# Rework of the hand-over from the shared FFN to the first expert steps: first sorted-row loads moved to the sync queue, the last low-part chunks of expert 0 moved to Pool, expert weight loads counted on one set of semaphores

A Trainium2 kernel in raw Bass, reviewed for correctness before it was run.

## The reference

~~~python
import numpy as np
import jax
import jax.numpy as jnp
def _softmax(x, axis=-1):
    return jax.nn.softmax(x, axis=axis)
def _gelu(x):
    return jax.nn.gelu(x, approximate=True)
def _silu(x):
    return jax.nn.silu(x)
def _sigmoid(x):
    return jax.nn.sigmoid(x)
def _layernorm(x, axis=-1, eps=1e-05):
    m = jnp.mean(x, axis=axis, keepdims=True)
    v = jnp.var(x, axis=axis, keepdims=True)
    return (x - m) / jnp.sqrt(v + eps)
def _scatter_add(tgt, idx, src, axis=0):
    return tgt.at[idx].add(src)
def _segment_sum(src, seg, n):
    return jax.ops.segment_sum(src, seg, n)
kernel_name = 'mk_adj_ffn_d1_adj_r2_495cfe'
def setup_inputs(seed: int=0):
    np.random.seed(seed)
    _w = jnp.asarray
    def _rec_inputs():
        import jax
        import jax.numpy as jnp
        _gk = jax.random.key(seed)
        x = 4.136e-05 + 0.9999 * jax.random.normal(jax.random.fold_in(_gk, 1), (2048, 256), jnp.float32)
        _a = jax.random.bernoulli(jax.random.fold_in(_gk, 2), 0.00195312, (2048, 2048))
        _a = jnp.logical_or(_a, jnp.swapaxes(_a, -1, -2))
        _af = _a.astype(jnp.float32)
        adj = _af
        return (x, adj)
    x, adj = _rec_inputs()
    def _L0_gnn_setup():
        import jax, jax.numpy as jnp
        import numpy as np
        N = 8192
        D_IN = 256
        D_OUT = 256
        AVG_DEG = 32.0
        key = jax.random.key(seed)
        k1, k2, k3, k4 = jax.random.split(key, 4)
        p = AVG_DEG / N
        adjacency = (jax.random.uniform(k1, (N, N)) < p).astype(jnp.float32)
        adjacency = jnp.maximum(adjacency, adjacency.T)
        node_degree = jnp.sum(adjacency, axis=1, keepdims=True) + 1.0
        x = jax.random.normal(k2, (N, D_IN), dtype=jnp.float32)
        W = jax.random.normal(k3, (D_IN, D_OUT), dtype=jnp.float32) * (1.0 / np.sqrt(D_IN))
        b = jax.random.normal(k4, (D_OUT,), dtype=jnp.float32) * 0.01
        return {'x': x, 'adjacency': adjacency, 'node_degree': node_degree, 'W': W, 'b': b}
    _L0_gnn_all = _L0_gnn_setup()
    _L0_gnn_in = {k: v for k, v in _L0_gnn_all.items() if k in ('W', 'b')}
    del _L0_gnn_all
    def _L0_ffn_setup():
        import jax, jax.numpy as jnp
        import numpy as np
        E = 8
        K = 1
        D = 256
        I = 1024
        B, T = (2, 1024)
        key = jax.random.key(seed)
        ks = jax.random.split(key, 7)
        s = 0.02
        x = jax.random.normal(ks[0], (B, T, D), jnp.float32)
        gate_w = jax.random.normal(ks[1], (E, D), jnp.float32) * s
        w1 = jax.random.normal(ks[2], (E, I, D), jnp.float32) * s
        w2 = jax.random.normal(ks[3], (E, D, I), jnp.float32) * s
        w3 = jax.random.normal(ks[4], (E, I, D), jnp.float32) * s
        sw1 = jax.random.normal(ks[5], (I, D), jnp.float32) * s
        sw2 = jax.random.normal(ks[6], (D, I), jnp.float32) * s
        return {'x': x, 'gate_w': gate_w, 'w1': w1, 'w2': w2, 'w3': w3, 'sw1': sw1, 'sw2': sw2}
    _L0_ffn_all = _L0_ffn_setup()
    _L0_ffn_in = {k: v for k, v in _L0_ffn_all.items() if k in ('gate_w', 'w1', 'w2', 'w3', 'sw1', 'sw2')}
    del _L0_ffn_all
    return {'x': x, 'adj': adj, 'L0_gnn_W': _L0_gnn_in['W'], 'L0_gnn_b': _L0_gnn_in['b'], 'L0_ffn_gate_w': _L0_ffn_in['gate_w'], 'L0_ffn_w1': _L0_ffn_in['w1'], 'L0_ffn_w2': _L0_ffn_in['w2'], 'L0_ffn_w3': _L0_ffn_in['w3'], 'L0_ffn_sw1': _L0_ffn_in['sw1'], 'L0_ffn_sw2': _L0_ffn_in['sw2']}
def reference(x, adj, L0_gnn_W, L0_gnn_b, L0_ffn_gate_w, L0_ffn_w1, L0_ffn_w2, L0_ffn_w3, L0_ffn_sw1, L0_ffn_sw2):
    import jax
    import jax.numpy as jnp
    def _L0_gnn_ref(x, adjacency, node_degree, W, b):
        import jax, jax.numpy as jnp
        import numpy as np
        N = 8192
        D_IN = 256
        D_OUT = 256
        AVG_DEG = 32.0
        n = adjacency.shape[0]
        a_hat = adjacency + jnp.eye(n, dtype=adjacency.dtype)
        dinv = jax.lax.rsqrt(node_degree)
        a_norm = dinv * a_hat * dinv
        pooled = a_norm @ x + x
        return jax.nn.relu(pooled @ W + b)
    def _L0_ffn_ref(x, gate_w, w1, w2, w3, sw1, sw2):
        import jax, jax.numpy as jnp
        import numpy as np
        E = 8
        K = 1
        D = 256
        I = 1024
        B, T = (2, 1024)
        xf = x.reshape(-1, D)
        logits = xf @ gate_w.T
        wts, idx = jax.lax.top_k(logits, K)
        wts = jax.nn.softmax(wts, axis=-1)
        comb = jnp.einsum('nke,nk->ne', jax.nn.one_hot(idx, E, dtype=xf.dtype), wts)
        h = jax.nn.silu(jnp.einsum('nd,eid->nei', xf, w1)) * jnp.einsum('nd,eid->nei', xf, w3)
        y = jnp.einsum('nei,edi->nd', h * comb[:, :, None], w2)
        y = y + jax.nn.gelu(xf @ sw1.T, approximate=False) @ sw2.T
        return y.reshape(x.shape)
    deg = jnp.maximum((adj != 0).astype(jnp.float32).sum(-1), 1.0)
    x = x + _L0_gnn_ref(_layernorm(x, axis=-1), adj, deg[..., None], L0_gnn_W, L0_gnn_b)
    x = x + _L0_ffn_ref(_layernorm(x, axis=-1)[None], L0_ffn_gate_w, L0_ffn_w1, L0_ffn_w2, L0_ffn_w3, L0_ffn_sw1, L0_ffn_sw2)[0]
    return x
_drawn_inputs = setup_inputs
def setup_inputs(seed=0):
    import zlib
    import numpy as np
    out = dict(_drawn_inputs(seed))
    spreads = {}
    factors = {'L0_gnn_b': 8.0}
    for name, (base, spread) in spreads.items():
        noise = np.random.default_rng([zlib.crc32(name.encode()), seed]).standard_normal(out[name].shape)
        drawn = base * np.exp(spread * noise) if base else spread * noise
        out[name] = jnp.asarray(drawn.astype(out[name].dtype))
    for name, factor in factors.items():
        out[name] = (out[name] * factor).astype(out[name].dtype)
    return out
~~~

## The kernel before

This version passed the check below.

Parts that the change does not touch are left out, as marked.

~~~python
from contextlib import ExitStack
import concourse.bass as bass
from concourse import mybir
F32 = mybir.dt.float32
F32R = mybir.dt.float32r
BF16 = mybir.dt.bfloat16
I32 = mybir.dt.int32
U32 = mybir.dt.uint32
ALU = mybir.AluOpType
ACT = mybir.ActivationFunctionType
AX_X = mybir.AxisListType.X
P = 128
BANK = 512
EPS = 1e-5
def gnn_moe(nc, x_in, adj_t, w_in, b_in, gate_t, experts, sw1_t, sw2_t, out):
    N, D = x_in.shape
    E = gate_t.shape[1]
    I = sw1_t.shape[1]
    NT = N // P
    KD = D // P
    NI = I // P
    QT = BANK // P
    NQ = NT // QT
    CJ = 2
    NC = NT // CJ
    RAW = 4
    TURN = NT - 4
    AR = 4
    HALF = 2 * P
    NB = 2 * NQ * NI
    STEPS = NT + E - 1
    WCOL = experts.shape[2]
    W2AT = 2 * KD * I
    EC = 12
    ECW = WCOL // EC
    ER = 4
    EP = [0, W2AT // 4, W2AT, WCOL]
    EUP = W2AT // ECW
    IH = I // BANK
    assert KD == 2 and IH == 2 and NT == NQ * QT and RAW % 2 == 0 and NC % RAW == 0
    ROW = D + 2
    REGION = N + P
    SPARE = E * REGION
    sorted_x = nc.dram_tensor("sorted_x", (SPARE + P, ROW), F32, kind="Internal").ap()
    XR = 4
    base = (nc.sbuf_base + 31) // 32 * 32
    top = [base]
    size = {F32: 4, F32R: 4, BF16: 2, I32: 4, U32: 4}
    def place(name, shape, dtype, at=None):
        n = size[dtype]
        for k in shape[1:]:
            n *= k
        n = (n + 31) // 32 * 32
        where = top if at is None else at
        t = nc.alloc_sbuf_tensor_at(name, shape, dtype, offset=where[0])
        where[0] += n
# ... lines 57 to 68 left out
    gel_lo = place("gel_lo", [P, 2, HALF], F32R)
    xs = place("xs", [P, XR, ROW], F32)
    pad_row = place("pad_row", [P, ROW], F32)
    xsT_hi = place("xsT_hi", [P, KD, P], F32R)
# ... lines 73 to 106 left out
    fill_row = place("fill_row", [P, E], I32)
    step_row = place("step_row", [P, STEPS], I32)
    step_at = place("step_at", [P, STEPS], F32)
    pos = place("pos", [P, NT], U32)
# ... lines 111 to 119 left out
    sw1_lo = place("sw1_lo", [P, KD, I], F32R)
    sw2_r = place("sw2_r", [P, NI, 2, D], F32R)
    sil = place("sil", [P, I], F32, sw_at)
    hid = place("hid", [P, I], F32, sw_at)
    hidT_hi = place("hidT_hi", [P, NI, P], F32R, sw_at)
    hidT_lo = place("hidT_lo", [P, NI, P], F32R, sw_at)
    assert sw_at[0] <= top[0]
    eraw = place("eraw", [P, ER, ECW], F32)
    front = [top[0]]
    ering = place("ering", [P, 2, 2, WCOL], F32R)
# ... lines 130 to 133 left out
    sw1_raw = place("sw1_raw", [P, KD, I], F32, front)
    sw2_raw = place("sw2_raw", [P, NI, D], F32, front)
    w_raw = place("w_raw", [P, KD, D], F32, front)
    w_hi = place("w_hi", [P, KD, D], F32R, front)
    w_lo = place("w_lo", [P, KD, D], F32R, front)
    bias = place("bias", [P, D], F32, front)
    agg_at = [front[0]]
    xnT_hi = place("xnT_hi", [P, 2, KD, P], F32R, front)
    xnT_lo = place("xnT_lo", [P, 2, KD, P], F32R, front)
    agg = place("agg", [P, QT, D], F32, agg_at)
    count = place("count", [P, 2, CJ, BANK], BF16, front)
    assert front[0] <= top[0], (front[0], top[0])
    LAST = (NQ - 2) * 2 * NI
    EARLY_RANKS_AT, STD_AT, THIRD_RANKS_AT, XF_AT, GATE_AT, RANKS_AT = 3, 6, 7, 8, 11, 14
    LATE_TANH_AT = 14
    DVE_AT, LOAD_AT, ROWS_AT = 26, 26, 29
    EARLY, MORE = 4, 8
    with ExitStack() as ctx:
        bank = [ctx.enter_context(nc.psum_tensor(f"bank{i}", [P, BANK], F32)) for i in range(8)]
        def xf_bank(q, b):
            return bank[(0 if q == NQ - 1 else 4) + b]
        def logit_bank(q, b):
            return bank[(0 if q == NQ - 1 else 6) + b]
        def shared_bank(hq, k):
            return bank[(6 if hq % 2 else 2) + k]
        def sem(name):
            return ctx.enter_context(nc.semaphore(name))
        x_loaded = [sem(f"x_loaded{g}") for g in range(NQ)]
        bias_loaded = sem("bias_loaded")
        w_loaded = sem("w_loaded")
        shared_loaded = sem("shared_loaded")
        gate_loaded = sem("gate_loaded")
        adj_loaded = [sem(f"adj_loaded{r}") for r in range(RAW)]
# ... lines 167 to 197 left out
        sh_ps = sem("sh_ps")
        sh_gelu = sem("sh_gelu")
        sh_hi = sem("sh_hi")
        sh_lo = sem("sh_lo")
        sh_used = sem("sh_used")
        sh_free = sem("sh_free")
        hot_ok = sem("hot_ok")
        rank_ps = sem("rank_ps")
        routed = sem("routed")
        z_top_ok = sem("z_top_ok")
        tanh_ok = sem("tanh_ok")
        pos_ok = sem("pos_ok")
        counted = sem("counted")
        scattered = sem("scattered")
        filled = sem("filled")
        ehi_first = [sem(f"ehi_first{h}") for h in range(3)]
        ehi_loaded = [sem(f"ehi_loaded{h}") for h in range(3)]
        eraw_loaded = [sem(f"eraw_loaded{s}") for s in range(ER)]
        elo_ok = sem("elo_ok")
        xs_loaded = [sem(f"xs_loaded{s}") for s in range(XR)]
        xsT_ps = sem("xsT_ps")
        xsT_hi_ok = sem("xsT_hi_ok")
        xsT_lo_ok = sem("xsT_lo_ok")
        up_ps = sem("up_ps")
        silu_ok = sem("silu_ok")
        hid_ok = sem("hid_ok")
        hidT_ps = sem("hidT_ps")
        hidT_hi_ok = sem("hidT_hi_ok")
        hidT_lo_ok = sem("hidT_lo_ok")
        steps_done = sem("steps_done")
        y_copied = sem("y_copied")
# ... lines 229 to 245 left out
        @block.sync
        def _(sp):
            def rows_of_x(g):
                sp.dma_start(resid[:, g * QT:(g + 1) * QT, :],
                             x_in[g * QT * P:(g + 1) * QT * P, :].rearrange("(t p) d -> p t d", p=P)
                             ).then_inc(x_loaded[g], 16)
            def chunk(q, c, n):
                if n is not None:
                    sp.wait_ge(adj_lo_ok, (n - RAW + 1) * CJ)
                    sp.wait_ge(adj_counted, (n - RAW + 1) * CJ)
                src = adj_t[c * CJ * P:(c + 1) * CJ * P, bass.ds(q * BANK, BANK)]
                sp.dma_start(araw[:, c % RAW, :, :], src.rearrange("(j p) i -> p j i", p=P)
                             ).then_inc(adj_loaded[c % RAW], 16)
            rows_of_x(0)
            for c in range(NC):
                if c + 1 < NQ:
                    rows_of_x(c + 1)
                chunk(0, c, c if c >= RAW else None)
            with sp.Fori(1, NQ) as q:
                for c in range(NC):
                    chunk(q, c, q * NC + c)
            for e in range(E):
                for c in range(EC):
                    n = e * EC + c
                    if n == MORE:
                        sp.wait_ge(counted, 1)
                        for a in range(E):
                            row = sp.value_load(fill_row[0:1, a:a + 1], min_val=0, max_val=SPARE - P)
                            sp.dma_start(sorted_x[bass.ds(row, P), :], pad_row[:]).then_inc(filled, 16)
                    if n >= ER:
                        sp.wait_ge(elo_ok, n - ER + 1)
                    sp.dma_start(eraw[:, c % ER, :], experts[e, :, c * ECW:(c + 1) * ECW]
                                 ).then_inc(eraw_loaded[c % ER], 16)
        @block.gpsimd
        def _(pool):
            selfs = [0]
            def then_wait(ins):
                selfs[0] += 1
                ins.then_inc(pool_self, 1)
                pool.wait_ge(pool_self, selfs[0])
            then_wait(pool.memset(ident[:], 0.0))
            pool.affine_select(out=ident[:], in_=ident[:], compare_op=ALU.not_equal, fill=1.0, base=0,
                               pattern=[[-1, P]], channel_multiplier=1).then_inc(consts, 1)
            then_wait(pool.memset(pad_row[:], 0.0))
            pool.memset(pad_row[:, D:D + 1], float(2 * NT * P)).then_inc(consts, 1)
            pool.iota(rows[:, :, D:D + 1], pattern=[[P, NT], [0, 1]], base=0, channel_multiplier=1,
                      allow_small_or_imprecise_dtypes=True).then_inc(consts, 1)
            then_wait(pool.memset(ones[:], 1.0))
            pool.affine_select(out=before[:], in_=ones[:], compare_op=ALU.is_gt, fill=0.0, base=0,
# ... lines 295 to 307 left out
            pool.iota(step_at[:], pattern=[[P, STEPS]], base=0, channel_multiplier=0,
                      allow_small_or_imprecise_dtypes=True).then_inc(consts, 1)
            def adj_lows(q, first, last):
                for j in range(first, last):
                    adj_low(j % (RAW * CJ), q * NT + j)
            def adj_low(u, n):
# ... lines 314 to 321 left out
                    pool.tensor_tensor(norm[:, t, :], norm[:, t, :], bias[:], ALU.add).then_inc(bias_added, 1)
            def shared_lows(first, n):
                if n == 0:
                    return
                def one(u, m):
                    pool.wait_ge(sh_hi, m + 1)
                    pool.tensor_tensor(gel_lo[:, u, :], gel[:, u, :], gel_hi[:, u, :].bitcast(F32),
                                       ALU.subtract).then_inc(sh_lo, 1)
                if n == 2:
                    for u in range(2):
                        one(u, first + u)
                else:
                    with pool.Fori(0, n // 2) as m:
                        for u in range(2):
                            one(u, m * 2 + (first + u))
            def expert_high(e, slot, h, loaded=ehi_loaded):
                src = experts[bass.ds(e, 1), :, :].rearrange("a p n -> (a p) n")
                pool.dma_start(ering[:, slot, 0, EP[h]:EP[h + 1]], src[:, EP[h]:EP[h + 1]]
                               ).then_inc(loaded[h], 16)
            def expert(e, slot, last=None):
                if last is not None:
                    pool.wait_ge(xsT_ps, last)
                    expert_high(e, slot, 0)
                    expert_high(e, slot, 1)
                for c in range(EC):
                    if c * ECW == EP[2] // 2 and last is not None:
                        pool.wait_ge(steps_done, last)
                        expert_high(e, slot, 2)
                    if c * ECW in EP:
                        pool.wait_ge(ehi_loaded[EP.index(c * ECW)], e * 16)
                    pool.wait_ge(eraw_loaded[c % ER], (e * (EC // ER) + (c // ER + 1)) * 16)
                    pool.tensor_tensor(ering[:, slot, 1, c * ECW:(c + 1) * ECW], eraw[:, c % ER, :],
                                       ering[:, slot, 0, c * ECW:(c + 1) * ECW].bitcast(F32),
                                       ALU.subtract).then_inc(elo_ok, 1)
            def scatter(q, first, last):
                pool.wait_ge(pos_ok, q + 1)
                for t in range(q * QT + first, q * QT + last):
                    pool.indirect_dma_start(out=sorted_x,
                                            out_offset=bass.IndirectOffsetOnAxis(ap=pos[:, t:t + 1], axis=0),
                                            in_=rows[:, t, :], in_offset=None).then_inc(scattered, 16)
            first_lows()
            adj_lows(1, 0, AR)
            for q in range(1, NQ):
                adj_lows(q, AR, NT)
                if q >= 2:
                    scatter(q - 2, 0, QT)
                if q < NQ - 1:
                    shared_lows((q - 1) * 2 * NI, NI)
                    for j in range(AR):
                        adj_lows(q + 1, j, j + 1)
                        shared_lows((q - 1) * 2 * NI + NI + j * NI // AR, NI // AR)
            shared_lows(LAST, 2)
            pool.wait_ge(agg_free, NT)
            for h in range(3):
                expert_high(0, 0, h, ehi_first)
                shared_lows(LAST + 2 + 2 * h, 2)
            pool.wait_ge(ln_ready, 2 * NT)
            for h in range(3):
                expert_high(1, 1, h)
            for i in range(QT):
                scatter(2, i, i + 1)
                shared_lows(LAST + 8 + 2 * i, 2)
            shared_lows(LAST + 16, 2)
            for i in range(QT):
                scatter(3, i, i + 1)
                shared_lows(LAST + 18 + 2 * i, 2)
            pool.wait_ge(routed, 1)
            pool.wait_ge(elo_ok, EC)
            expert(1, 1)
            with pool.Fori(1, E // 2) as pair:
                for u in range(2):
                    last = pool.value_load(end_i[0:1, bass.ds(pair * 2 + (u - 2), 1)], min_val=1, max_val=STEPS + 1)
                    expert(pair * 2 + u, u, last)
            pool.wait_ge(x2_stored, 16)
            for s in range(STEPS):
                pool.wait_ge(token_ok, s + 1)
                pool.wait_ge(y_ok, s + 1)
                pool.indirect_dma_start(out=out, out_offset=bass.IndirectOffsetOnAxis(ap=row_token[:, s:s + 1], axis=0),
                                        in_=y_rows[:, s, :], in_offset=None, bounds_check=NT * P - 1,
                                        oob_is_err=False, compute_op=ALU.add).then_inc(out_stored, 16)
            pool.wait_ge(out_stored, 16 * STEPS)
        @block.scalar
        def _(act):
            act.dma_start(w_raw[:], w_in.rearrange("(k p) n -> p k n", p=P)).then_inc(w_loaded, 16)
# ... lines 406 to 422 left out
            def adj_high(u, loads, used):
                act.wait_ge(adj_loaded[u // CJ], loads * 16)
                if used is not None:
                    act.wait_ge(agg_tile, used)
                act.activation(a_hi[:, u % AR, :], araw[:, u // CJ, u % CJ, :], ACT.Copy).then_inc(adj_hi_ok, 1)
# ... lines 428 to 435 left out
            LATER = (6, 9)
            for t in range(NT):
                if t % QT == 2 and t // QT + 1 < NQ:
                    stds(t // QT + 1)
                if t + 1 < NT:
                    xn_high(t + 1)
                adj_high(t % (RAW * CJ), t // (RAW * CJ) + 1, t - AR + 1 if t >= AR else None)
                z_high(t)
                if t == LATER[0]:
                    act.dma_start(gate_raw[:], gate_t.rearrange("(k p) n -> p k n", p=P)).then_inc(gate_loaded, 16)
                    act.dma_start(sw1_raw[:], sw1_t.rearrange("(k p) n -> p k n", p=P)).then_inc(shared_loaded, 16)
                elif t == LATER[1]:
                    act.dma_start(sw2_raw[:], sw2_t.rearrange("(k p) n -> p k n", p=P)).then_inc(shared_loaded, 16)
            def adj_highs(q, first, last):
                for j in range(first, last):
                    n = q * NT + j
                    adj_high(n % (RAW * CJ), n // (RAW * CJ) + 1, n - AR + 1)
# ... lines 453 to 459 left out
            def xfT_highs(q):
                for b in range(2):
                    act.wait_ge(xfT_ps, 2 * q + b + 1)
                    act.activation(two_tiles(xfT_hi, q, b),
                                   xf_bank(q, b)[:, :].rearrange("p (t k n) -> p t k n", t=2, k=KD),
                                   ACT.Copy).then_inc(xfT_hi_ok, 1)
            def shared_blocks(first, n):
                def one(u, m, early):
                    act.wait_ge(sh_ps, m + 1)
# ... lines 469 to 494 left out
            for q in range(1, NQ):
# ... lines 496 to 504 left out
                if q == 1:
                    act.wait_ge(consts, 2)
                    act.dma_start(sorted_x[SPARE:SPARE + P, :], pad_row[:]).then_inc(filled, 16)
                if q < NQ - 1:
                    shared_blocks((q - 1) * 2 * NI, NI // 2)
                    tanh_of_z(q - 1)
                    shared_blocks((q - 1) * 2 * NI + NI // 2, NI // 2)
                    for j in range(AR):
                        adj_highs(q + 1, j, j + 1)
                        shared_blocks((q - 1) * 2 * NI + NI + j * NI // AR, NI // AR)
            shared_blocks(LAST, STD_AT)
            stds(2 * NQ - 1)
            tanh_of_z(NQ - 2)
            shared_blocks(LAST + STD_AT, XF_AT - STD_AT)
            xfT_highs(NQ - 1)
            shared_blocks(LAST + XF_AT, LATE_TANH_AT - XF_AT)
            tanh_of_z(NQ - 1)
            shared_blocks(LAST + LATE_TANH_AT, LOAD_AT - LATE_TANH_AT)
            def load_rows(s, u):
                row = act.value_load(step_row[0:1, bass.ds(s, 1)], min_val=0, max_val=SPARE)
                act.dma_start(xs[:, u, :], sorted_x[bass.ds(row, P), :]).then_inc(xs_loaded[u], 16)
            def rows_high(n):
                act.wait_ge(xsT_ps, n)
                act.activation(xsT_hi[:], xsT_in(n - 1).rearrange("p (k n) -> p k n", k=KD), ACT.Copy
                               ).then_inc(xsT_hi_ok, 1)
            def silus(s):
                for h in range(IH):
                    act.wait_ge(up_ps, s * IH + (h + 1))
                    act.activation(sil[:, h * BANK:(h + 1) * BANK], bank[h][:, :], ACT.Silu).then_inc(silu_ok, 1)
            def y_copy(s):
                act.wait_ge(steps_done, s + 2)
                act.activation(y_rows[:, bass.ds(s, 1), :].rearrange("p a d -> p (a d)"), bank[6][:, 0:D],
                               ACT.Copy).then_inc(y_copied, 1)
            def hid_highs(s):
                for h in range(IH):
                    act.wait_ge(hidT_ps, s * IH + (h + 1))
                    act.activation(hidT_hi[:, h * 4:(h + 1) * 4, :],
                                   bank[4 + h][:, :].rearrange("p (k n) -> p k n", n=P), ACT.Copy
                                   ).then_inc(hidT_hi_ok, 1)
            def step(s, u):
                if not isinstance(s, int) or s + 2 < STEPS:
                    act.wait_ge(hid_ok, (s - 1) * IH)
                    load_rows(s + 2, (u + 2) % XR)
                silus(s)
                if not isinstance(s, int) or s + 1 < STEPS:
                    rows_high(s + 2)
                y_copy(s - 1)
                hid_highs(s)
            act.wait_ge(routed, 1)
            act.wait_ge(scattered, 16 * NT)
            act.wait_ge(filled, 16 * (E + 1))
            for s in range(3):
                load_rows(s, s)
            shared_blocks(LAST + LOAD_AT, 4 * NI - LOAD_AT - 2)
            rows_high(1)
            shared_blocks(NB - 2, 2)
            load_table(ACT.Silu)
            silus(0)
            rows_high(2)
            hid_highs(0)
            act.wait_ge(sh_free, 2 * 2 * NQ)
            act.dma_start(out.rearrange("(t p) d -> p t d", p=P), resid[:]).then_inc(x2_stored, 16)
            with act.Fori(0, (STEPS - 3) // XR) as i:
                for u in range(XR):
                    step(i * XR + (1 + u), (1 + u) % XR)
            for s in range(STEPS - 2, STEPS):
                step(s, s % XR)
            y_copy(STEPS - 1)
        @block.vector
        def _(dve):
# ... lines 575 to 581 left out
            dve.memset(gate_r[:].bitcast(F32), 0.0).then_inc(dve_consts, 1)
            def statistics(tiles_of, first, last):
                for i in range(first, last):
                    chained(dve.bn_stats(stats[:, i, :], resid[:, tiles_of[i], :]))
            def aggregates():
# ... lines 587 to 589 left out
            def variances(tiles_of):
                statistics(tiles_of, 0, QT)
                aggregates()
            def normalize(k, tiles_of, first=0, last=QT):
                if first == 0:
                    dve.wait_ge(std_ready, k + 1)
                    chained(dve.reciprocal(rstd[:], std[:]))
                    settle()
                for i, t in list(enumerate(tiles_of))[first:last]:
                    dve.tensor_scalar(norm[:, t, :], resid[:, t, :], mv[:, i, 0:1], rstd[:, i:i + 1],
                                      ALU.subtract, ALU.mult).then_inc(ln_ready, 1)
# ... lines 601 to 611 left out
            def count_chunk(q, r, loads, n, first):
                dve.wait_ge(adj_loaded[r], loads * 16)
                into = count[:, q % 2, :, :]
                if first:
                    dve.tensor_scalar(into, araw[:, r, :, :], 0.0, None, ALU.not_equal).then_inc(adj_counted, CJ)
                else:
                    dve.wait_ge(adj_counted, n * CJ)
# ... lines 619 to 627 left out
            for t in range(NT):
# ... lines 629 to 634 left out
                if g < NQ and i < 2:
                    statistics(group(g), 2 * i, 2 * i + 2)
                elif g < NQ:
                    normalize(g, group(g), 2 * (i - 2), 2 * (i - 1))
                z_low(t)
# ... lines 640 to 644 left out
            def split_shared():
# ... lines 646 to 651 left out
                dve.tensor_tensor(sw2_r[:, :, 1, :], sw2_raw[:], sw2_r[:, :, 0, :].bitcast(F32),
                                  ALU.subtract).then_inc(split_lo, 1)
            def count_chunks(q, first, last):
                for c in range(first, last):
                    n = q * NC + c
                    count_chunk(q, c % RAW, n // RAW + 1, n, c == 0)
            def inverse_degree(q):
                dve.wait_ge(deg_ps, q + 1)
                chained(dve.tensor_scalar(deg[:], bank[5][:, 0:QT], 1.0, None, ALU.max))
                settle()
                dve.reciprocal(dinv2[:], deg[:]).then_inc(dinv_ok, 1)
# ... lines 663 to 696 left out
            def add_shared(hq):
                dve.wait_ge(sh_used, (hq + 1) * NI)
                for k in range(2):
                    chained(dve.tensor_tensor(resid[:, hq * 2 + k, :], shared_bank(hq, k)[:, 0:D],
# ... lines 701 to 755 left out
                if q < NQ - 1:
                    choose(q - 1)
                finish_gnn(q)
                if q < NQ - 1:
                    place_rows(q - 1)
                    add_shared(2 * (q - 1))
                    add_shared(2 * (q - 1) + 1)
            dve.wait_ge(ln_ready, NT + (NQ - 1) * QT)
            variances(group(NQ - 1))
            choose(NQ - 2)
            normalize(2 * NQ - 1, group(NQ - 1))
            place_rows(NQ - 2)
            xfT_lows(NQ - 1)
            def low_chunk(c):
                if c * ECW in EP:
                    dve.wait_ge(ehi_first[EP.index(c * ECW)], 16)
                dve.wait_ge(eraw_loaded[c % ER], (c // ER + 1) * 16)
                dve.tensor_tensor(ering[:, 0, 1, c * ECW:(c + 1) * ECW], eraw[:, c % ER, :],
                                  ering[:, 0, 0, c * ECW:(c + 1) * ECW].bitcast(F32),
                                  ALU.subtract).then_inc(elo_ok, 1)
            for c in range(EARLY):
                low_chunk(c)
            logits(NQ - 1)
            choose(NQ - 1)
            add_shared(2 * (NQ - 2))
            place_rows(NQ - 1)
            settle()
            dve.tensor_copy(fill_row[:], rank_base[:]).then_inc(counted, 1)
            step(dve.tensor_tensor(counts[:], rank_base[:], first_row[:], ALU.subtract))
            step(dve.tensor_tensor(r_e[:], counts[:].rearrange("p (e a) -> p e a", a=1).to_broadcast([P, E, NT]),
                                   k128[:], ALU.is_gt))
            step(dve.tensor_reduce(tiles[:], r_e[:], AX_X, ALU.add))
            step(dve.tensor_scalar(tiles[:], tiles[:], 1.0, None, ALU.max))
            step(dve.tensor_tensor(r_e[:, :, 0:E], per_e(tiles[:], E), upto[:], ALU.mult))
            step(dve.tensor_reduce(ends[:], r_e[:, :, 0:E], AX_X, ALU.add))
            step(dve.tensor_tensor(r_s[:], per_e(ends[:], STEPS), s_iota[:], ALU.is_le))
            step(dve.tensor_reduce(step_f[:], r_s[:], AX_X, ALU.add))
            step(dve.tensor_scalar(step_i[:], step_f[:], float(E - 1), None, ALU.min))
            step(dve.tensor_scalar(step_slot[:], step_i[:], 1, None, ALU.bitwise_and))
            step(dve.tensor_scalar(step_f[:], step_f[:], float(E - 1), float(EC), ALU.min, ALU.mult))
            step(dve.tensor_scalar(step_chunks[:], step_f[:], float(EUP), None, ALU.add))
            step(dve.tensor_scalar(end_i[:], ends[:], 1.0, None, ALU.add))
            step(dve.tensor_scalar(gap[:], tiles[:], float(-P), float(REGION), ALU.mult, ALU.add))
            step(dve.tensor_tensor(r_s[:], r_s[:], per_e(gap[:], STEPS), ALU.mult))
            step(dve.tensor_reduce(step_f[:], r_s[:], AX_X, ALU.add))
            step(dve.tensor_tensor(step_f[:], step_f[:], step_at[:], ALU.add))
            dve.tensor_scalar(step_row[:], step_f[:], float(SPARE), None, ALU.min).then_inc(routed, 1)
            add_shared(2 * NQ - 3)
            def rows_low(n, u):
                dve.wait_ge(xsT_hi_ok, n)
                dve.tensor_tensor(xsT_lo[:], xsT_in(n - 1).rearrange("p (k n) -> p k n", k=KD),
                                  xsT_hi[:].bitcast(F32), ALU.subtract).then_inc(xsT_lo_ok, 1)
                dve.tensor_copy(row_token[:, bass.ds(n - 1, 1)], xs[:, u, D:D + 1]).then_inc(token_ok, 1)
            for c in range(EARLY, MORE):
                low_chunk(c)
            dve.wait_ge(sh_used, LAST + DVE_AT)
            for m in range(LAST + DVE_AT, NB):
                if m == NB - 2:
                    rows_low(1, 0)
                dve.wait_ge(sh_hi, m + 1)
                dve.tensor_tensor(gel_lo[:, m % 2, :], gel[:, m % 2, :], gel_hi[:, m % 2, :].bitcast(F32),
                                  ALU.subtract).then_inc(sh_lo, 1)
                if m == LAST + DVE_AT:
                    add_shared(2 * NQ - 2)
                elif m - (LAST + DVE_AT) <= EC - MORE:
                    low_chunk(MORE + m - (LAST + DVE_AT) - 1)
            def hids(s, u):
                for h in range(IH):
                    dve.wait_ge(silu_ok, s * IH + (h + 1))
                    dve.scalar_tensor_tensor(hid[:, h * BANK:(h + 1) * BANK], bank[2 + h][:, :],
                                             xs[:, u, D + 1:D + 2],
                                             sil[:, h * BANK:(h + 1) * BANK], ALU.mult, ALU.mult
                                             ).then_inc(hid_ok, 1)
            def hid_lows(s):
                for h in range(IH):
                    dve.wait_ge(hidT_hi_ok, s * IH + (h + 1))
                    dve.tensor_tensor(hidT_lo[:, h * 4:(h + 1) * 4, :],
                                      bank[4 + h][:, :].rearrange("p (k n) -> p k n", n=P),
                                      hidT_hi[:, h * 4:(h + 1) * 4, :].bitcast(F32), ALU.subtract
                                      ).then_inc(hidT_lo_ok, 1)
            def y_add(s):
                dve.wait_ge(y_copied, s + 1)
                y = y_rows[:, bass.ds(s, 1), :].rearrange("p a d -> p (a d)")
                dve.tensor_tensor(y, bank[6][:, D:2 * D], y, ALU.add).then_inc(y_ok, 1)
            hids(0, 0)
# ... lines 841 to 856 left out
        def _(pe):
# ... lines 858 to 881 left out
            def agg_part(j, s, n, first=False):
                pe.wait_ge(adj_lo_ok, n + 1)
                zt = zz[:, bass.ds(j, 1), :, :].rearrange("p a h d -> p (a h d)")
                for it in range(QT):
                    if first and not (isinstance(n, int) and n == 0):
# ... lines 887 to 933 left out
            def xf_transposes(q):
                if q == NQ - 1:
                    pe.wait_ge(agg_free, NT)
                elif q > 0:
                    pe.wait_ge(sh_gelu, 2 * q * NI)
                for it in range(QT):
                    t = q * QT + it
# ... lines 941 to 957 left out
            def shared_up(m):
                hq, ib = m // NI, m % NI
                q, half = hq // 2, hq % 2
                if m >= 2:
# ... lines 962 to 970 left out
            def shared_down(m):
                hq, ib = m // NI, m % NI
                if ib == 0:
                    if hq % 2:
# ... lines 975 to 981 left out
                for k in range(2):
                    pe.matmul(shared_bank(hq, k)[:, :], gel_hi[:, m % 2, k * P:(k + 1) * P],
                              sw2_r[:, ib, :, :].rearrange("p h d -> p (h d)"), start=ib == 0, stop=False)
                    ins = pe.matmul(shared_bank(hq, k)[:, 0:D], gel_lo[:, m % 2, k * P:(k + 1) * P],
                                    sw2_r[:, ib, 0, :], start=False, stop=ib == NI - 1)
                ins.then_inc(sh_used, 1)
            def shared(first, n, between={}, to_end=True):
# ... lines 989 to 1006 left out
            def rows_transpose(s, u, loads):
                pe.wait_ge(xs_loaded[u], loads * 16)
                transposes(xsT_in(s), xs[:, u, 0:D]).then_inc(xsT_ps, 1)
            def degrees_read(q):
                return lambda: pe.wait_ge(dinv_ok, q + 1)
            for q in range(1, NQ):
# ... lines 1013 to 1016 left out
                if q < NQ - 1:
                    shared((q - 1) * 2 * NI, 2 * NI, {1: degrees_read(q), EARLY_RANKS_AT: lambda: ranks(q - 1)})
            shared(LAST, 4 * NI, {1: degrees_read(NQ - 1), THIRD_RANKS_AT: lambda: ranks(NQ - 2),
                                  XF_AT: lambda: xf_transposes(NQ - 1), GATE_AT: lambda: gate(NQ - 1),
                                  RANKS_AT: lambda: ranks(NQ - 1), 4 * NI - 1: lambda: rows_transpose(0, 0, 1)}, False)
            def up(s):
                chunks = pe.value_load(step_chunks[0:1, bass.ds(s, 1)], min_val=EUP, max_val=E * EC)
                slot = pe.value_load(step_slot[0:1, bass.ds(s, 1)], min_val=0, max_val=1)
                pe.wait_ge(elo_ok, chunks)
                pe.wait_ge(xsT_lo_ok, s + 1)
                for h in range(IH):
                    if not isinstance(s, int) or s > 0:
                        pe.wait_ge(hid_ok, s * IH + (h - 1))
                    for w in range(2):
                        n = 0
                        for k in range(KD):
                            at = (w * KD + k) * I + h * BANK
                            for a, part in ((xsT_hi, 0), (xsT_lo, 0), (xsT_hi, 1)):
                                ins = pe.matmul(bank[2 * w + h][:, :], a[:, k, :],
                                                ering[:, bass.ds(slot, 1), part, at:at + BANK].rearrange(
                                                    "p a n -> p (a n)"),
                                                start=n == 0, stop=n == 3 * KD - 1)
                                n += 1
                    ins.then_inc(up_ps, 1)
            def hid_transposes(s):
                for h in range(IH):
                    pe.wait_ge(hid_ok, s * IH + (h + 1))
                    if h == 1 and isinstance(s, int) and s == 0:
                        pe.wait_ge(xsT_lo_ok, 2)
                    for k in range(NI // IH):
                        ins = pe.transpose(bank[4 + h][:, k * P:(k + 1) * P],
                                           hid[:, h * BANK + k * P:h * BANK + (k + 1) * P], ident[:])
                    ins.then_inc(hidT_ps, 1)
            def down(s):
                chunks = pe.value_load(step_chunks[0:1, bass.ds(s, 1)], min_val=EUP, max_val=E * EC)
                slot = pe.value_load(step_slot[0:1, bass.ds(s, 1)], min_val=0, max_val=1)
                pe.wait_ge(elo_ok, chunks + (EC - EUP))
                if not isinstance(s, int) or s > 0:
                    pe.wait_ge(y_ok, s)
                for k in range(NI):
                    if k % (NI // IH) == 0:
                        pe.wait_ge(hidT_lo_ok, s * IH + (k // (NI // IH) + 1))
                    w2 = ering[:, bass.ds(slot, 1), :, W2AT + k * D:W2AT + (k + 1) * D].rearrange("p a h n -> p (a h) n")
                    pe.matmul(bank[6][:, :], hidT_hi[:, k, :], w2, start=k == 0, stop=False)
                    ins = pe.matmul(bank[6][:, 0:D], hidT_lo[:, k, :],
                                    ering[:, bass.ds(slot, 1), 0, W2AT + k * D:W2AT + (k + 1) * D].rearrange(
                                        "p a n -> p (a n)"),
                                    start=False, stop=k == NI - 1)
                ins.then_inc(steps_done, 1)
            pe.wait_ge(routed, 1)
            pe.wait_ge(sh_free, 2 * (2 * NQ - 1))
            up(0)
# ... lines 1069 to 1074 left out
            def one_step(s, u, loads):
                up(s)
                if loads is not None:
                    rows_transpose(s + 1, (u + 1) % XR, loads)
                else:
# ... lines 1080 to 1085 left out
            for s in range(STEPS - 2, STEPS):
                one_step(s, s % XR, (s + 1) // XR + 1 if s + 1 < STEPS else None)
            down(STEPS - 1)
def kernel(x, adj, L0_gnn_W, L0_gnn_b, L0_ffn_gate_w, L0_ffn_w1, L0_ffn_w2, L0_ffn_w3, L0_ffn_sw1, L0_ffn_sw2):
# ... lines 1090 to 1110 left out
    args = [nc.dram_tensor(k, v.shape, mybir.dt.from_np(v.dtype), kind="ExternalInput").ap()
            for k, v in arrays.items()]
    out = nc.dram_tensor("out", np.asarray(x).shape, F32, kind="ExternalOutput").ap()
# ... lines 1114 to 1117 left out
~~~

## The change

The change takes work off ScalarE and VectorE near the end of the shared FFN. The first three gathers of sorted rows are issued by the sync engine once routing, scatter and fill are complete, so ScalarE runs its shared blocks without a pause for these loads. Pool computes chunks 8 to 11 of expert 0's low parts through the general `expert` routine, then goes straight on to expert 1. Expert 0's high-part loads use the same `ehi_loaded` semaphores as the other experts, with expert `e` waiting for `(e + 1) * 16`.

~~~diff
--- before.py
+++ after.py
@@ -145,10 +145,11 @@
     assert front[0] <= top[0], (front[0], top[0])
     LAST = (NQ - 2) * 2 * NI
     EARLY_RANKS_AT, STD_AT, THIRD_RANKS_AT, XF_AT, GATE_AT, RANKS_AT = 3, 6, 7, 8, 11, 14
     LATE_TANH_AT = 14
-    DVE_AT, LOAD_AT, ROWS_AT = 26, 26, 29
+    DVE_AT = 26
     EARLY, MORE = 4, 8
+    FIRST_ROWS = 3
     with ExitStack() as ctx:
         bank = [ctx.enter_context(nc.psum_tensor(f"bank{i}", [P, BANK], F32)) for i in range(8)]
         def xf_bank(q, b):
             return bank[(0 if q == NQ - 1 else 4) + b]
@@ -209,9 +210,8 @@
         pos_ok = sem("pos_ok")
         counted = sem("counted")
         scattered = sem("scattered")
         filled = sem("filled")
-        ehi_first = [sem(f"ehi_first{h}") for h in range(3)]
         ehi_loaded = [sem(f"ehi_loaded{h}") for h in range(3)]
         eraw_loaded = [sem(f"eraw_loaded{s}") for s in range(ER)]
         elo_ok = sem("elo_ok")
         xs_loaded = [sem(f"xs_loaded{s}") for s in range(XR)]
@@ -275,8 +275,15 @@
                     if n >= ER:
                         sp.wait_ge(elo_ok, n - ER + 1)
                     sp.dma_start(eraw[:, c % ER, :], experts[e, :, c * ECW:(c + 1) * ECW]
                                  ).then_inc(eraw_loaded[c % ER], 16)
+                    if n == EC - 1:
+                        sp.wait_ge(routed, 1)
+                        sp.wait_ge(scattered, 16 * NT)
+                        sp.wait_ge(filled, 16 * (E + 1))
+                        for i in range(FIRST_ROWS):
+                            row = sp.value_load(step_row[0:1, i:i + 1], min_val=0, max_val=SPARE)
+                            sp.dma_start(xs[:, i, :], sorted_x[bass.ds(row, P), :]).then_inc(xs_loaded[i], 16)
         @block.gpsimd
         def _(pool):
             selfs = [0]
             def then_wait(ins):
@@ -333,23 +340,23 @@
                 else:
                     with pool.Fori(0, n // 2) as m:
                         for u in range(2):
                             one(u, m * 2 + (first + u))
-            def expert_high(e, slot, h, loaded=ehi_loaded):
+            def expert_high(e, slot, h):
                 src = experts[bass.ds(e, 1), :, :].rearrange("a p n -> (a p) n")
                 pool.dma_start(ering[:, slot, 0, EP[h]:EP[h + 1]], src[:, EP[h]:EP[h + 1]]
-                               ).then_inc(loaded[h], 16)
-            def expert(e, slot, last=None):
+                               ).then_inc(ehi_loaded[h], 16)
+            def expert(e, slot, last=None, first=0):
                 if last is not None:
                     pool.wait_ge(xsT_ps, last)
                     expert_high(e, slot, 0)
                     expert_high(e, slot, 1)
-                for c in range(EC):
+                for c in range(first, EC):
                     if c * ECW == EP[2] // 2 and last is not None:
                         pool.wait_ge(steps_done, last)
                         expert_high(e, slot, 2)
                     if c * ECW in EP:
-                        pool.wait_ge(ehi_loaded[EP.index(c * ECW)], e * 16)
+                        pool.wait_ge(ehi_loaded[EP.index(c * ECW)], (e + 1) * 16)
                     pool.wait_ge(eraw_loaded[c % ER], (e * (EC // ER) + (c // ER + 1)) * 16)
                     pool.tensor_tensor(ering[:, slot, 1, c * ECW:(c + 1) * ECW], eraw[:, c % ER, :],
                                        ering[:, slot, 0, c * ECW:(c + 1) * ECW].bitcast(F32),
                                        ALU.subtract).then_inc(elo_ok, 1)
@@ -372,9 +379,9 @@
                         shared_lows((q - 1) * 2 * NI + NI + j * NI // AR, NI // AR)
             shared_lows(LAST, 2)
             pool.wait_ge(agg_free, NT)
             for h in range(3):
-                expert_high(0, 0, h, ehi_first)
+                expert_high(0, 0, h)
                 shared_lows(LAST + 2 + 2 * h, 2)
             pool.wait_ge(ln_ready, 2 * NT)
             for h in range(3):
                 expert_high(1, 1, h)
@@ -384,11 +391,12 @@
             shared_lows(LAST + 16, 2)
             for i in range(QT):
                 scatter(3, i, i + 1)
                 shared_lows(LAST + 18 + 2 * i, 2)
+            pool.wait_ge(elo_ok, MORE)
+            expert(0, 0, first=MORE)
+            expert(1, 1)
             pool.wait_ge(routed, 1)
-            pool.wait_ge(elo_ok, EC)
-            expert(1, 1)
             with pool.Fori(1, E // 2) as pair:
                 for u in range(2):
                     last = pool.value_load(end_i[0:1, bass.ds(pair * 2 + (u - 2), 1)], min_val=1, max_val=STEPS + 1)
                     expert(pair * 2 + u, u, last)
@@ -518,9 +526,9 @@
             shared_blocks(LAST + STD_AT, XF_AT - STD_AT)
             xfT_highs(NQ - 1)
             shared_blocks(LAST + XF_AT, LATE_TANH_AT - XF_AT)
             tanh_of_z(NQ - 1)
-            shared_blocks(LAST + LATE_TANH_AT, LOAD_AT - LATE_TANH_AT)
+            shared_blocks(LAST + LATE_TANH_AT, 4 * NI - LATE_TANH_AT - 2)
             def load_rows(s, u):
                 row = act.value_load(step_row[0:1, bass.ds(s, 1)], min_val=0, max_val=SPARE)
                 act.dma_start(xs[:, u, :], sorted_x[bass.ds(row, P), :]).then_inc(xs_loaded[u], 16)
             def rows_high(n):
@@ -550,13 +558,8 @@
                     rows_high(s + 2)
                 y_copy(s - 1)
                 hid_highs(s)
             act.wait_ge(routed, 1)
-            act.wait_ge(scattered, 16 * NT)
-            act.wait_ge(filled, 16 * (E + 1))
-            for s in range(3):
-                load_rows(s, s)
-            shared_blocks(LAST + LOAD_AT, 4 * NI - LOAD_AT - 2)
             rows_high(1)
             shared_blocks(NB - 2, 2)
             load_table(ACT.Silu)
             silus(0)
@@ -767,9 +770,9 @@
             place_rows(NQ - 2)
             xfT_lows(NQ - 1)
             def low_chunk(c):
                 if c * ECW in EP:
-                    dve.wait_ge(ehi_first[EP.index(c * ECW)], 16)
+                    dve.wait_ge(ehi_loaded[EP.index(c * ECW)], 16)
                 dve.wait_ge(eraw_loaded[c % ER], (c // ER + 1) * 16)
                 dve.tensor_tensor(ering[:, 0, 1, c * ECW:(c + 1) * ECW], eraw[:, c % ER, :],
                                   ering[:, 0, 0, c * ECW:(c + 1) * ECW].bitcast(F32),
                                   ALU.subtract).then_inc(elo_ok, 1)
@@ -816,10 +819,8 @@
                 dve.tensor_tensor(gel_lo[:, m % 2, :], gel[:, m % 2, :], gel_hi[:, m % 2, :].bitcast(F32),
                                   ALU.subtract).then_inc(sh_lo, 1)
                 if m == LAST + DVE_AT:
                     add_shared(2 * NQ - 2)
-                elif m - (LAST + DVE_AT) <= EC - MORE:
-                    low_chunk(MORE + m - (LAST + DVE_AT) - 1)
             def hids(s, u):
                 for h in range(IH):
                     dve.wait_ge(silu_ok, s * IH + (h + 1))
                     dve.scalar_tensor_tensor(hid[:, h * BANK:(h + 1) * BANK], bank[2 + h][:, :],
~~~

## The check

The check is the build for the chip, then a run in the instruction-level simulator with its race detector on. The run must end, and the outputs must be finite and agree with the reference within bounds. The ways it can end:

A. it passes
B. a data race: two accesses to the same memory (SBUF, PSUM or DRAM) that nothing orders, a PSUM bank conflict among them
C. a semaphore race: a wait that different increments can meet, or an increment or clear that is not ordered with a wait and can change what the wait sees
D. deadlock or hang: instructions wait on each other for ever, whether the build finds the cycle, the simulator stops, or the run times out
E. NaN or inf turns up in an output or on the way
F. wrong values: finite, but they differ from the reference by more than the check allows
G. a read of memory that was never written or still holds another tile's data, or an access out of bounds
H. the build refuses the kernel: no space, an operand or instruction that the hardware rules do not allow, or a check of the builder such as low-precision accumulation
I. the chip stops the program with an error

## The review, before the run

**Sizes.** `W2AT` = 4096, `WCOL` = 6144 and `ECW` = 512, so `EP` = [0, 1024, 4096, 6144]. Chunks 0, 2 and 8 carry the high-part waits for h = 0, 1, 2. `EUP` = 8, `LAST` = 32, `NB` = 64.

**`ehi_loaded` (least trust).** Expert 0's three loads used to count on `ehi_first`. They now share `ehi_loaded[h]` with expert 1.
- Pool issues `expert_high(0, 0, h)`, then `pool.wait_ge(ln_ready, 2 * NT)`, then `expert_high(1, 1, h)`. Nothing there waits for `ehi_loaded[h]` to reach 16.
- The last `ln_ready` increments come from DVE's `normalize(2 * NQ - 1, ...)`. In DVE order that precedes `low_chunk(0)`, whose wait is `dve.wait_ge(ehi_loaded[...], 16)`.
- Expert 1's loads may therefore be issued, and may increment, before DVE performs its wait for 16.
- The same holds for h = 1 at chunk 2. For h = 2, Pool's own wait for 16 at chunk 8 comes after both loads were issued.
- With two unordered loads of 16 each, the value 16 does not identify expert 0's load. It can come from expert 1's load or from a mix of partial completions.
- The Trainium skill (DMA: Bandwidth & Descriptors) says completion on one queue is not FIFO. It also says two transfers in flight on one semaphore can satisfy a wait before the first has landed. Sharing the Pool queue therefore does not close this.
- The data behind the wait is `ering[:, 0, 0, ...]`, which `low_chunk` subtracts. The same ambiguity leaves that read unordered with its load.
- Expert 1's wait for 32 needs both loads and is sound. From expert 2 on, Pool has waited for the earlier total before issuing the next load.

**`elo_ok`.** DVE adds 8 (`EARLY` = 4, then 4 to 7). Pool waits `pool.wait_ge(elo_ok, MORE)` and adds 4. The two engines' increments are ordered. PE's thresholds of 8 and 12 for expert 0 still match.

**`eraw` ring.** Chunk n waits for `n - ER + 1` low chunks, so chunk 11 needs 8, which DVE supplies. Chunk 12 needs 9, which Pool supplies. Safe.

**Deadlock.** SP blocks on `routed`, `scattered` and `filled` only after chunk 11 is issued, so Pool's chunks 8 to 11 can all arrive. All scatters are issued before Pool's `elo_ok` wait. `filled` gets 8 increments of 16 from SP and one from ScalarE, matching `16 * (E + 1)`. PE blocks on `xs_loaded[0]` only at shared index 31, and SP's loads depend on nothing later. No cycle found.

**Expert 1 before Pool's `routed` wait.** Its chunks need `eraw` loads that SP issues after its own `sp.wait_ge(routed, 1)`, so the order holds transitively. `end_i` is still read after Pool's `routed` wait.

**ScalarE without `scattered` and `filled`.** `rows_high(1)` waits on `xsT_ps`. PE raises that after `xs_loaded[0]`, and SP issued that load after both waits. Later `sorted_x` reads are ordered.

**`xs` slots.** Slots 0 to 2 are first filled by SP, and slot 3 by ScalarE. Refilling slot 0 for step 4 waits for `hid_ok` ≥ 2, after step 0's load was consumed. The same pattern holds for slots 1 and 2, so `xs_loaded` is not ambiguous.

**Shared blocks.** ScalarE covers 46 to 61 in one run, then 62 and 63. Pool's lows end at 57 and DVE takes 58 to 63. No block is missed or repeated.

**Shapes, space, numerics.** The added `value_load` calls use the same form as the `fill_row` loads. No buffer is added and three semaphores go away. The subtraction is unchanged. No new PSUM access appears.

The one open suspicion is the threshold of 16 on a semaphore that two unordered loads increment. The race detector should report it at the semaphore, though it might name the `ering` read instead.

Chances: A 12%, B 9%, C 72%, D 2%, E 1%, F 1%, G 1%, H 1%, I 1%.

Forecast: C

## The result

The version failed with a semaphore race.

~~~text
SemaphoreRace: DVE (I-2771) waits for semaphore $158 ehi_loaded0 >= 16, which can be met by Pool (I-873) (incremented it to 16) and also by Pool (I-889) (incremented it to 32): on hardware the wait may pass after either.
~~~

## The repair

A later version passed the same check. Against the failing version:

~~~diff
--- before.py
+++ after.py
@@ -205,18 +205,19 @@
         hot_ok = sem("hot_ok")
         rank_ps = sem("rank_ps")
         routed = sem("routed")
         z_top_ok = sem("z_top_ok")
         tanh_ok = sem("tanh_ok")
         pos_ok = sem("pos_ok")
         counted = sem("counted")
         scattered = sem("scattered")
         filled = sem("filled")
+        ehi_first = [sem(f"ehi_first{h}") for h in range(3)]
         ehi_loaded = [sem(f"ehi_loaded{h}") for h in range(3)]
         eraw_loaded = [sem(f"eraw_loaded{s}") for s in range(ER)]
         elo_ok = sem("elo_ok")
         xs_loaded = [sem(f"xs_loaded{s}") for s in range(XR)]
         xsT_ps = sem("xsT_ps")
         xsT_hi_ok = sem("xsT_hi_ok")
         xsT_lo_ok = sem("xsT_lo_ok")
         up_ps = sem("up_ps")
         silu_ok = sem("silu_ok")
@@ -335,33 +336,37 @@
                     pool.tensor_tensor(gel_lo[:, u, :], gel[:, u, :], gel_hi[:, u, :].bitcast(F32),
                                        ALU.subtract).then_inc(sh_lo, 1)
                 if n == 2:
                     for u in range(2):
                         one(u, first + u)
                 else:
                     with pool.Fori(0, n // 2) as m:
                         for u in range(2):
                             one(u, m * 2 + (first + u))
-            def expert_high(e, slot, h):
+            def expert_high(e, slot, h, loaded=ehi_loaded):
                 src = experts[bass.ds(e, 1), :, :].rearrange("a p n -> (a p) n")
                 pool.dma_start(ering[:, slot, 0, EP[h]:EP[h + 1]], src[:, EP[h]:EP[h + 1]]
-                               ).then_inc(ehi_loaded[h], 16)
+                               ).then_inc(loaded[h], 16)
             def expert(e, slot, last=None, first=0):
                 if last is not None:
                     pool.wait_ge(xsT_ps, last)
                     expert_high(e, slot, 0)
                     expert_high(e, slot, 1)
                 for c in range(first, EC):
                     if c * ECW == EP[2] // 2 and last is not None:
                         pool.wait_ge(steps_done, last)
                         expert_high(e, slot, 2)
                     if c * ECW in EP:
-                        pool.wait_ge(ehi_loaded[EP.index(c * ECW)], (e + 1) * 16)
+                        high = EP.index(c * ECW)
+                        if first > 0:
+                            pool.wait_ge(ehi_first[high], 16)
+                        else:
+                            pool.wait_ge(ehi_loaded[high], e * 16)
                     pool.wait_ge(eraw_loaded[c % ER], (e * (EC // ER) + (c // ER + 1)) * 16)
                     pool.tensor_tensor(ering[:, slot, 1, c * ECW:(c + 1) * ECW], eraw[:, c % ER, :],
                                        ering[:, slot, 0, c * ECW:(c + 1) * ECW].bitcast(F32),
                                        ALU.subtract).then_inc(elo_ok, 1)
             def scatter(q, first, last):
                 pool.wait_ge(pos_ok, q + 1)
                 for t in range(q * QT + first, q * QT + last):
                     pool.indirect_dma_start(out=sorted_x,
                                             out_offset=bass.IndirectOffsetOnAxis(ap=pos[:, t:t + 1], axis=0),
@@ -374,19 +379,19 @@
                     scatter(q - 2, 0, QT)
                 if q < NQ - 1:
                     shared_lows((q - 1) * 2 * NI, NI)
                     for j in range(AR):
                         adj_lows(q + 1, j, j + 1)
                         shared_lows((q - 1) * 2 * NI + NI + j * NI // AR, NI // AR)
             shared_lows(LAST, 2)
             pool.wait_ge(agg_free, NT)
             for h in range(3):
-                expert_high(0, 0, h)
+                expert_high(0, 0, h, ehi_first)
                 shared_lows(LAST + 2 + 2 * h, 2)
             pool.wait_ge(ln_ready, 2 * NT)
             for h in range(3):
                 expert_high(1, 1, h)
             for i in range(QT):
                 scatter(2, i, i + 1)
                 shared_lows(LAST + 8 + 2 * i, 2)
             shared_lows(LAST + 16, 2)
             for i in range(QT):
@@ -765,19 +770,19 @@
                     add_shared(2 * (q - 1) + 1)
             dve.wait_ge(ln_ready, NT + (NQ - 1) * QT)
             variances(group(NQ - 1))
             choose(NQ - 2)
             normalize(2 * NQ - 1, group(NQ - 1))
             place_rows(NQ - 2)
             xfT_lows(NQ - 1)
             def low_chunk(c):
                 if c * ECW in EP:
-                    dve.wait_ge(ehi_loaded[EP.index(c * ECW)], 16)
+                    dve.wait_ge(ehi_first[EP.index(c * ECW)], 16)
                 dve.wait_ge(eraw_loaded[c % ER], (c // ER + 1) * 16)
                 dve.tensor_tensor(ering[:, 0, 1, c * ECW:(c + 1) * ECW], eraw[:, c % ER, :],
                                   ering[:, 0, 0, c * ECW:(c + 1) * ECW].bitcast(F32),
                                   ALU.subtract).then_inc(elo_ok, 1)
             for c in range(EARLY):
                 low_chunk(c)
             logits(NQ - 1)
             choose(NQ - 1)
             add_shared(2 * (NQ - 2))
~~~

## Which parts matter

Each of these was run through the same check:

- only the part of the repair at lines 214 to 214 (from `ehi_loaded = [sem(f"ehi_loaded{h}") for h in range(3)]`) of the failing version: failed with a semaphore race, as before
- only the part of the repair at lines 344 to 347 (from `def expert_high(e, slot, h):`) of the failing version: failed with a semaphore race, as before
- the repair without its part at lines 358 to 358 (from `pool.wait_ge(ehi_loaded[EP.index(c * ECW)], (e + 1) * 16)`) of the failing version: deadlocked ("DeadlockException: Deadlock detected! / simulate(): machine quiescent with 7 timeline(s) still parked — deadlock: /   core 0 I-2058: parked on SemWait { wait: SyncWait { sync_type: semaphore, id: 176, ant_name: Some("up_ps"), wait_mode: sem_ge_reg, wait_value: None, wait_reg: Some("Activation_tmp_2055") }, receive_overhead_ns: 8 }")
- the repair without its part at lines 383 to 383 (from `expert_high(0, 0, h)`) of the failing version: deadlocked ("DeadlockException: Deadlock detected! / simulate(): machine quiescent with 45 timeline(s) still parked — deadlock: /   core 0 I-1914: parked on SemWait { wait: SyncWait { sync_type: semaphore, id: 152, ant_name: Some("z_top_ok"), wait_mode: sem_ge_imm, wait_value: Some(4), wait_reg: None }, receive_overhead_ns: 8 }")
- the repair without its part at lines 774 to 774 (from `dve.wait_ge(ehi_loaded[EP.index(c * ECW)], 16)`) of the failing version: passed the check

## Why

**The fault.** The change drops `ehi_first` and counts expert 0's high-part loads on the semaphores that expert 1's loads use. In Pool's code the order is `expert_high(0, 0, h)` with some `shared_lows`, then `pool.wait_ge(ln_ready, 2 * NT)`, then `expert_high(1, 1, h)`. For h = 0 the first load brings `ehi_loaded[0]` to 16 and the second brings it to 32.

DVE waits for it in `low_chunk` with `dve.wait_ge(ehi_loaded[EP.index(c * ECW)], 16)`. `EP` is [0, 1024, 4096, 6144] and `ECW` is 512, so the wait on index 0 belongs to chunk 0, the first `low_chunk` call.

No printed line holds expert 1's load back until that wait has passed. DVE's last `normalize` supplies the final `ln_ready` increments and stands before `low_chunk(0)` in DVE's code. Pool can therefore issue expert 1's loads while DVE has not yet waited. A wait for at least 16 can be met by the increment to 16 or by the one to 32, which is what the message says of I-873 and I-889.

The waits for h = 1 (DVE, chunk 2) and h = 2 (now Pool, chunk 8) also ask for 16 on a semaphore with two such loads. The message names only `ehi_loaded0`, so the run does not show those two reported.

**What the repair does.** Expert 0's loads go back to `ehi_first`, which has one increment of 16 per semaphore. `ehi_loaded` then starts with expert 1, and its waits return to `e * 16`. Pool's partial call (`first > 0`) waits on `ehi_first` at chunk 8.

**Which parts matter.**
- Re-creating the semaphores alone, or the `loaded` argument alone, still races. Neither changes which semaphore any load increments.
- Without the part at line 383, expert 0's loads still count on `ehi_loaded`. DVE parks at `low_chunk(0)` on `ehi_first`, which nothing increments. The run deadlocked; its message shows a wait on `z_top_ok`. `choose(NQ - 1)` stands after `low_chunk(0)` in DVE's code, which fits, but the lines that raise `z_top_ok` are left out.
- Without the part at line 358, expert 1 waits for 32 on `ehi_loaded[0]`, which holds only expert 1's 16. The next increment comes from expert 2's `expert_high`, later in Pool's own code, so Pool blocks itself. The `up_ps` wait in the message lies downstream.
- Without the part at line 774, the check passed. So separating the loads and adjusting Pool's waits is enough for the check. In that variant DVE waits for 16 on `ehi_loaded`, which is expert 1's load, yet it subtracts `ering[:, 0, 0, ...]`, which expert 0's load fills. For h = 0 and 1 no printed line then waits on `ehi_first`.

That last variant makes the semaphore unambiguous but does not name the right load. The part at line 774 does name it, so the full repair is a cure by the code.

**Unrelated.** The repair keeps the row loads on SP, Pool's chunks 8 to 11 and ScalarE's longer shared run. They are not the cause.

**Not settled.** The evidence does not show why the detector accepted the variant without line 774; ordering the two loads by their shared queue would fit, but nothing printed says so. No run kept one semaphore set and made Pool wait between the two experts' loads.

## On a chip

It could do harm, depending on timing: the Trainium skill's page on DMA says that two transfers in flight on one semaphore can fill a wait's count before the first has landed, and that sharing a queue does not order their completion. DVE would then subtract stale bytes of `ering[:, 0, 0, ...]` and leave wrong low parts for expert 0. Expert 0's load is issued before expert 1's, with `shared_lows` work and the `ln_ready` wait between them, and no run here shows how often that margin would fail.

## The review in hindsight

The review named the fault and the letter. The deciding step was "With two unordered loads of 16 each, the value 16 does not identify expert 0's load", reached by placing Pool's two issues around the `ln_ready` wait and showing that DVE's last `normalize` releases Pool before `low_chunk(0)`. It also refused to accept the shared Pool queue as an ordering.

Its hedge that the detector "might name the `ering` read instead" finds little support. In the run without line 774, the printed code has DVE wait on no high-part load but expert 1's before it reads expert 0's high part, and the check still passed. The review's closing of the `elo_ok`, `eraw`, `xs` and deadlock questions is consistent with the repair, which leaves those parts as they were and passes.

## What to carry to other kernels

When two semaphores are merged, list every load that increments the joint one and ask whether a later load can be issued before each earlier threshold has been waited for. If it can, and nothing orders its issue after the first load's completion, a wait for the first total does not identify the first load, even when one engine issues both. When splitting them again, move the increments and the thresholds together: two partial repairs here deadlocked. A pass alone does not prove that a wait names the right load, since one variant passed while waiting on another expert's load.
